# Deeper rotation and reordered turns in the routed-expert pipeline of a decoder layer kernel

A Trainium2 kernel in raw Bass, reviewed for correctness before it was run.

## The reference

~~~python
import numpy as np
import jax
import jax.numpy as jnp
def _softmax(x, axis=-1):
    return jax.nn.softmax(x, axis=axis)
def _gelu(x):
    return jax.nn.gelu(x, approximate=True)
def _silu(x):
    return jax.nn.silu(x)
def _sigmoid(x):
    return jax.nn.sigmoid(x)
def _layernorm(x, axis=-1, eps=1e-05):
    m = jnp.mean(x, axis=axis, keepdims=True)
    v = jnp.var(x, axis=axis, keepdims=True)
    return (x - m) / jnp.sqrt(v + eps)
def _scatter_add(tgt, idx, src, axis=0):
    return tgt.at[idx].add(src)
def _segment_sum(src, seg, n):
    return jax.ops.segment_sum(src, seg, n)
kernel_name = 'mk_decoder_preln_d1_seqx_r8_5b6403'
def setup_inputs(seed: int=0):
    np.random.seed(seed)
    _w = jnp.asarray
    def _rec_inputs():
        import jax
        import jax.numpy as jnp
        _rk = jax.random.key(seed)
        x = -0.0002928 + 1 * jax.random.normal(jax.random.fold_in(_rk, 1), (32, 128, 128), jnp.float32)
        _lenS = 128 - jax.random.randint(jax.random.fold_in(_rk, 7), (32,), 0, max(1, 128 // 4) + 1, jnp.int32)
        _lenS2 = 77 - jax.random.randint(jax.random.fold_in(_rk, 8), (32,), 0, max(1, 77 // 4) + 1, jnp.int32)
        _ctx_1024P = jax.random.normal(jax.random.fold_in(_rk, 11), (32, 16, 128), jnp.float32)
        _ctx_1024c = jax.random.dirichlet(jax.random.fold_in(_rk, 511), 0.3 * jnp.ones((16,), jnp.float32), (32, 77))
        _ctx_1024t = jnp.einsum('bsk,bkd->bsd', _ctx_1024c, _ctx_1024P)
        _ctx_1024t = _ctx_1024t * jax.lax.rsqrt(jnp.mean(jnp.square(_ctx_1024t)) + 1e-12) * 0.953939
        ctx_1024 = -1.39393e-06 + 0.999914 * (_ctx_1024t + 0.3 * jax.random.normal(jax.random.fold_in(_rk, 611), (32, 77, 128), jnp.float32))
        return (x, ctx_1024)
    x, ctx_1024 = _rec_inputs()
    def _L0_attn_setup():
        import jax, jax.numpy as jnp
        import numpy as np
        B, L, D, H = (2, 256, 128, 16)
        HD = D // H
        ROPE_BASE = 10000.0
        def _rope(x):
            seq, hd = (x.shape[2], x.shape[3])
            inv_freq = 1.0 / ROPE_BASE ** (jnp.arange(0, hd, 2, dtype=jnp.float32) / hd)
            freqs = jnp.arange(seq, dtype=jnp.float32)[:, None] * inv_freq
            cos = jnp.repeat(jnp.cos(freqs), 2, axis=-1)
            sin = jnp.repeat(jnp.sin(freqs), 2, axis=-1)
            xp = x.reshape(*x.shape[:-1], hd // 2, 2)
            x_rot = jnp.stack([-xp[..., 1], xp[..., 0]], axis=-1).reshape(x.shape)
            return x * cos + x_rot * sin
        key = jax.random.key(seed)
        ks = jax.random.split(key, 9)
        s = 1.0 / np.sqrt(D)
        mk = lambda k: jax.random.normal(k, (D, D), dtype=jnp.float32) * s
        return {'x': jax.random.normal(ks[0], (B, L, D), dtype=jnp.float32), 'Wq': mk(ks[1]), 'bq': jnp.zeros((D,), jnp.float32), 'Wk': mk(ks[2]), 'bk': jnp.zeros((D,), jnp.float32), 'Wv': mk(ks[3]), 'bv': jnp.zeros((D,), jnp.float32), 'Wp': mk(ks[4]), 'bp': jnp.zeros((D,), jnp.float32)}
    _L0_attn_all = _L0_attn_setup()
    _L0_attn_in = {k: v for k, v in _L0_attn_all.items() if k in ('Wq', 'bq', 'Wk', 'bk', 'Wv', 'bv', 'Wp', 'bp')}
    del _L0_attn_all
    def _L0_xattn_setup():
        import jax, jax.numpy as jnp
        import numpy as np
        D_MODEL = 128
        N_HEAD = 16
        D_K = D_MODEL // N_HEAD
        def _split_heads(x):
            B, S, _ = x.shape
            return x.reshape(B, S, N_HEAD, D_K).transpose(0, 2, 1, 3)
        key = jax.random.key(seed)
        ks = jax.random.split(key, 11)
        B, S = (2, 256)
        scale = 1.0 / np.sqrt(D_MODEL)
        inp = {'q': jax.random.normal(ks[0], (B, S, D_MODEL), jnp.float32), 'k': jax.random.normal(ks[1], (B, S, D_MODEL), jnp.float32), 'v': jax.random.normal(ks[2], (B, S, D_MODEL), jnp.float32), 'Wq': jax.random.normal(ks[3], (D_MODEL, D_MODEL), jnp.float32) * scale, 'bq': jnp.zeros((D_MODEL,), jnp.float32), 'Wk': jax.random.normal(ks[4], (D_MODEL, D_MODEL), jnp.float32) * scale, 'bk': jnp.zeros((D_MODEL,), jnp.float32), 'Wv': jax.random.normal(ks[5], (D_MODEL, D_MODEL), jnp.float32) * scale, 'bv': jnp.zeros((D_MODEL,), jnp.float32), 'Wo': jax.random.normal(ks[6], (D_MODEL, D_MODEL), jnp.float32) * scale, 'bo': jnp.zeros((D_MODEL,), jnp.float32)}
        return inp
    _L0_xattn_all = _L0_xattn_setup()
    _L0_xattn_in = {k: v for k, v in _L0_xattn_all.items() if k in ('Wq', 'bq', 'Wk', 'bk', 'Wv', 'bv', 'Wo', 'bo')}
    del _L0_xattn_all
    def _L0_ffn_setup():
        import jax, jax.numpy as jnp
        import numpy as np
        D = 128
        H = 512
        E = 8
        B = 2
        T = 256
        LN_EPS = 1e-05
        def _layer_norm(r, gamma, beta):
            mu = jnp.mean(r, axis=-1, keepdims=True)
            var = jnp.mean(jnp.square(r - mu), axis=-1, keepdims=True)
            return (r - mu) * jax.lax.rsqrt(var + LN_EPS) * gamma + beta
        key = jax.random.key(seed)
        ks = jax.random.split(key, 9)
        s_in = 1.0 / np.sqrt(D)
        s_hid = 1.0 / np.sqrt(H)
        x = jax.random.normal(ks[0], (B, T, D), dtype=jnp.float32)
        Wg = jax.random.uniform(ks[1], (D, E), jnp.float32, -s_in, s_in)
        bg = jax.random.uniform(ks[2], (E,), jnp.float32, -s_in, s_in)
        W1 = jax.random.uniform(ks[3], (E, D, H), jnp.float32, -s_in, s_in)
        b1 = jax.random.uniform(ks[4], (E, H), jnp.float32, -s_in, s_in)
        W2 = jax.random.uniform(ks[5], (E, H, D), jnp.float32, -s_hid, s_hid)
        b2 = jax.random.uniform(ks[6], (E, D), jnp.float32, -s_hid, s_hid)
        gamma = jnp.ones((D,), jnp.float32)
        beta = jnp.zeros((D,), jnp.float32)
        return {'x': x, 'Wg': Wg, 'bg': bg, 'W1': W1, 'b1': b1, 'W2': W2, 'b2': b2, 'gamma': gamma, 'beta': beta}
    _L0_ffn_all = _L0_ffn_setup()
    _L0_ffn_in = {k: v for k, v in _L0_ffn_all.items() if k in ('Wg', 'bg', 'W1', 'b1', 'W2', 'b2', 'gamma', 'beta')}
    del _L0_ffn_all
    return {'x': x, 'ctx_1024': ctx_1024, 'L0_attn_Wq': _L0_attn_in['Wq'], 'L0_attn_bq': _L0_attn_in['bq'], 'L0_attn_Wk': _L0_attn_in['Wk'], 'L0_attn_bk': _L0_attn_in['bk'], 'L0_attn_Wv': _L0_attn_in['Wv'], 'L0_attn_bv': _L0_attn_in['bv'], 'L0_attn_Wp': _L0_attn_in['Wp'], 'L0_attn_bp': _L0_attn_in['bp'], 'L0_xattn_Wq': _L0_xattn_in['Wq'], 'L0_xattn_bq': _L0_xattn_in['bq'], 'L0_xattn_Wk': _L0_xattn_in['Wk'], 'L0_xattn_bk': _L0_xattn_in['bk'], 'L0_xattn_Wv': _L0_xattn_in['Wv'], 'L0_xattn_bv': _L0_xattn_in['bv'], 'L0_xattn_Wo': _L0_xattn_in['Wo'], 'L0_xattn_bo': _L0_xattn_in['bo'], 'L0_ffn_Wg': _L0_ffn_in['Wg'], 'L0_ffn_bg': _L0_ffn_in['bg'], 'L0_ffn_W1': _L0_ffn_in['W1'], 'L0_ffn_b1': _L0_ffn_in['b1'], 'L0_ffn_W2': _L0_ffn_in['W2'], 'L0_ffn_b2': _L0_ffn_in['b2'], 'L0_ffn_gamma': _L0_ffn_in['gamma'], 'L0_ffn_beta': _L0_ffn_in['beta']}
def reference(x, ctx_1024, L0_attn_Wq, L0_attn_bq, L0_attn_Wk, L0_attn_bk, L0_attn_Wv, L0_attn_bv, L0_attn_Wp, L0_attn_bp, L0_xattn_Wq, L0_xattn_bq, L0_xattn_Wk, L0_xattn_bk, L0_xattn_Wv, L0_xattn_bv, L0_xattn_Wo, L0_xattn_bo, L0_ffn_Wg, L0_ffn_bg, L0_ffn_W1, L0_ffn_b1, L0_ffn_W2, L0_ffn_b2, L0_ffn_gamma, L0_ffn_beta):
    import jax
    import jax.numpy as jnp
    def _L0_attn_ref(x, Wq, bq, Wk, bk, Wv, bv, Wp, bp):
        import jax, jax.numpy as jnp
        import numpy as np
        B, L, D, H = (2, 256, 128, 16)
        HD = D // H
        ROPE_BASE = 10000.0
        def _rope(x):
            seq, hd = (x.shape[2], x.shape[3])
            inv_freq = 1.0 / ROPE_BASE ** (jnp.arange(0, hd, 2, dtype=jnp.float32) / hd)
            freqs = jnp.arange(seq, dtype=jnp.float32)[:, None] * inv_freq
            cos = jnp.repeat(jnp.cos(freqs), 2, axis=-1)
            sin = jnp.repeat(jnp.sin(freqs), 2, axis=-1)
            xp = x.reshape(*x.shape[:-1], hd // 2, 2)
            x_rot = jnp.stack([-xp[..., 1], xp[..., 0]], axis=-1).reshape(x.shape)
            return x * cos + x_rot * sin
        b, l, d = x.shape
        to_heads = lambda t: t.reshape(b, l, H, HD).transpose(0, 2, 1, 3)
        q = to_heads(x @ Wq + bq)
        k = to_heads(x @ Wk + bk)
        v = to_heads(x @ Wv + bv)
        q = _rope(q)
        k = _rope(k)
        scores = jnp.einsum('bhic,bhjc->bhij', q, k) / np.sqrt(HD)
        attn = jax.nn.softmax(scores, axis=-1)
        out = jnp.einsum('bhij,bhjc->bhic', attn, v)
        out = out.transpose(0, 2, 1, 3).reshape(b, l, d)
        return out @ Wp + bp
    def _L0_xattn_ref(q, k, v, Wq, bq, Wk, bk, Wv, bv, Wo, bo):
        import jax, jax.numpy as jnp
        import numpy as np
        D_MODEL = 128
        N_HEAD = 16
        D_K = D_MODEL // N_HEAD
        def _split_heads(x):
            B, S, _ = x.shape
            return x.reshape(B, S, N_HEAD, D_K).transpose(0, 2, 1, 3)
        qh = _split_heads(q @ Wq.T + bq)
        kh = _split_heads(k @ Wk.T + bk)
        vh = _split_heads(v @ Wv.T + bv)
        score = jnp.einsum('bhqd,bhkd->bhqk', qh, kh) / jnp.sqrt(jnp.float32(D_K))
        attn = jax.nn.softmax(score, axis=-1)
        out = jnp.einsum('bhqk,bhkd->bhqd', attn, vh)
        B, H, S, Dk = out.shape
        out = out.transpose(0, 2, 1, 3).reshape(B, S, H * Dk)
        return out @ Wo.T + bo
    def _L0_ffn_ref(x, Wg, bg, W1, b1, W2, b2, gamma, beta):
        import jax, jax.numpy as jnp
        import numpy as np
        D = 128
        H = 512
        E = 8
        B = 2
        T = 256
        LN_EPS = 1e-05
        def _layer_norm(r, gamma, beta):
            mu = jnp.mean(r, axis=-1, keepdims=True)
            var = jnp.mean(jnp.square(r - mu), axis=-1, keepdims=True)
            return (r - mu) * jax.lax.rsqrt(var + LN_EPS) * gamma + beta
        logits = jnp.einsum('btd,de->bte', x, Wg) + bg
        top2_vals, top2_idx = jax.lax.top_k(logits, 2)
        scores = jax.nn.softmax(top2_vals, axis=-1)
        onehot = jax.nn.one_hot(top2_idx, E, dtype=x.dtype)
        combine = jnp.einsum('btk,btke->bte', scores, onehot)
        h = jnp.einsum('btd,edh->bteh', x, W1) + b1[None, None]
        h = jax.nn.gelu(h, approximate=False)
        y = jnp.einsum('bteh,ehd->bted', h, W2) + b2[None, None]
        out = jnp.einsum('bted,bte->btd', y, combine)
        return _layer_norm(x + out, gamma, beta)
    x = x + _L0_attn_ref(_layernorm(x, axis=-1), L0_attn_Wq, L0_attn_bq, L0_attn_Wk, L0_attn_bk, L0_attn_Wv, L0_attn_bv, L0_attn_Wp, L0_attn_bp)
    x = x + _L0_xattn_ref(_layernorm(x, axis=-1), ctx_1024, ctx_1024, L0_xattn_Wq, L0_xattn_bq, L0_xattn_Wk, L0_xattn_bk, L0_xattn_Wv, L0_xattn_bv, L0_xattn_Wo, L0_xattn_bo)
    x = x + _L0_ffn_ref(_layernorm(x, axis=-1), L0_ffn_Wg, L0_ffn_bg, L0_ffn_W1, L0_ffn_b1, L0_ffn_W2, L0_ffn_b2, L0_ffn_gamma, L0_ffn_beta)
    return x
_drawn_inputs = setup_inputs
def setup_inputs(seed=0):
    import zlib
    import numpy as np
    out = dict(_drawn_inputs(seed))
    spreads = {'L0_attn_bq': (0.0, 0.561),
     'L0_attn_bk': (0.0, 0.639),
     'L0_attn_bv': (0.0, 0.1),
     'L0_attn_bp': (0.0, 0.1),
     'L0_xattn_bq': (0.0, 0.342),
     'L0_xattn_bk': (0.0, 0.8),
     'L0_xattn_bv': (0.0, 0.1),
     'L0_xattn_bo': (0.0, 0.1),
     'L0_ffn_gamma': (1.0, 0.2),
     'L0_ffn_beta': (0.0, 0.1)}
    factors = {'L0_ffn_bg': 3.588, 'L0_ffn_b1': 8.0, 'L0_ffn_b2': 6.479}
    for name, (base, spread) in spreads.items():
        noise = np.random.default_rng([zlib.crc32(name.encode()), seed]).standard_normal(out[name].shape)
        drawn = base * np.exp(spread * noise) if base else spread * noise
        out[name] = jnp.asarray(drawn.astype(out[name].dtype))
    for name, factor in factors.items():
        out[name] = (out[name] * factor).astype(out[name].dtype)
    return out
~~~

## The kernel before

This version passed the check below.

Parts that the change does not touch are left out, as marked.

~~~python
import concourse.bass as bass
from concourse import mybir
from contextlib import ExitStack
F32 = mybir.dt.float32
F16 = mybir.dt.float16
BF16 = mybir.dt.bfloat16
I32 = mybir.dt.int32
U32 = mybir.dt.uint32
ALU = mybir.AluOpType
ACT = mybir.ActivationFunctionType
AX = mybir.AxisListType
P = 128
SEQS, L, D, LC = 32, 128, 128, 77
H, HD = 16, 8
GS = 4
NG = SEQS // GS
TOK = GS * L
CTOK = GS * LC
NJ, NB = 4, 4
VW = 32
INST = 2 * GS
SCALE = 1.0 / 8.0 ** 0.5
EPS = 1e-5
E, HID = 8, 512
NTOK = SEQS * L
TOPK = 2
HC = HID // P
REGION = NTOK + P
NT = -(-((NTOK * TOPK) // P + E - 1) // 4) * 4
PAYW = D + 2
SPARE = E * REGION
YROWS = TOPK * NTOK
BACKGROUND = {
    (2, 1): [("x2t0", 1, "q2")], (2, 2): [("q20", 0, "q2")], (2, 3): [("gq20", 1, "q2")],
    (3, 0): [("xnt", 0, "next")], (3, 1): [("x2t1", 1, "q2")], (3, 2): [("q21", 0, "q2")], (3, 3): [("gq21", 1, "q2")],
    (4, 0): [("q", 0, "next"), ("rq", 1, "next")],
    (4, 1): [("k", 0, "next"), ("x2t2", 1, "q2")],
    (4, 2): [("rk", 1, "next"), ("q22", 0, "q2")],
    (4, 3): [("v", 0, "next"), ("gq22", 1, "q2")],
    (5, 0): [("gq0", 0, "next")], (5, 1): [("gq1", 0, "next"), ("x2t3", 1, "q2")],
    (5, 2): [("gq2", 1, "next"), ("q23", 0, "q2")], (5, 3): [("gq3", 0, "next"), ("gq23", 1, "q2")],
# ... lines 42 to 52 left out
NEXT_ITEMS = [it for t in range(2, 8) for j in range(NJ) for it in items_at(t, j, ("next",))]
TAIL_ITEMS = order_of((0, 1), lambda t: ("tail",))
PRO_ORDER = NEXT_ITEMS + order_of((0, 1), lambda t: ("own",))
BODY_ORDER = order_of((2, 3, 4, 5, 6, 7), lambda t: ("q2", "next", "x3")) + order_of((0, 1), lambda t: ("own", "tail"))
LAST_ORDER = order_of((2, 3, 4, 5, 6, 7), lambda t: ("q2", "x3")) + order_of((0, 1), lambda t: ("tail",))
class Phase:
# ... lines 59 to 61 left out
    def item(self, name):
# ... lines 63 to 65 left out
        body = sum(b == bank for _, b in BODY_ORDER)
        base = 0 if self.kind == "before" else self.g * body + before
        return bank, base + on_bank.index(name) + 1
    def kinds(self, t):
# ... lines 70 to 76 left out
def decoder_layer(nc, x, ctx_t, w_self, b_self, bp, w_cross, b_cross, bo, wg, bg, w1, b1, w2, b2,
# ... lines 78 to 80 left out
    with stack:
        def sb(name, shape, dt=F32):
            return stack.enter_context(nc.sbuf_tensor(name, shape, dt))
        def pb(name, shape, dt=F32):
            return stack.enter_context(nc.psum_tensor(name, shape, dt))
        def sem(name):
            return stack.enter_context(nc.semaphore(name))
        x_rows = x.rearrange("(g i) l d -> l g i d", i=GS)
        out_rows = out.rearrange("s l d -> l s d")
        routed = nc.dram_tensor("routed", (SPARE + P, PAYW), F32, kind="Internal").ap()
        expert_out = nc.dram_tensor("expert_out", (YROWS + P, D), F32, kind="Internal").ap()
# ... lines 92 to 158 left out
        xn3t = sb("xn3t", [P, TOK])
        pay = sb("pay", [P, GS, TOPK, PAYW])
        lg = sb("lg", [P, GS, E])
        top = sb("top", [P, GS, 8])
        topi = sb("topi", [P, GS, 8], U32)
        topf = sb("topf", [P, GS, TOPK])
        hot = sb("hot", [P, GS, TOPK, E])
        hotb = sb("hotb", [P, GS, E], BF16)
        gap = sb("gap", [P, GS])
# ... lines 168 to 173 left out
        slot = sb("slot", [P, GS, E])
        picked = sb("picked", [P, GS, TOPK, E])
        destf = sb("destf", [P, GS, TOPK])
        dest = sb("dest", [P, GS, TOPK], I32)
        w1s = sb("w1s", [P, E * HID])
        w2s = sb("w2s", [P, E * HID])
        b1s = sb("b1s", [P, E * HC])
        b2row = sb("b2row", [P, E * D])
        edges = sb("edges", [1, SEQS + NT])
        filler = sb("filler", [P, PAYW])
        counts = sb("counts", [1, E])
        countsi = sb("countsi", [1, E], I32)
        over = sb("over", [1, E, SEQS])
        tiles = sb("tiles", [1, 4, E])
        ones8 = sb("ones8", [1, E])
        isof = sb("isof", [1, 2, NT, E])
        tabf = sb("tabf", [1, 4, NT])
        tab = sb("tab", [1, 4, NT], I32)
        xr = sb("xr", [P, 4, PAYW])
        xt = sb("xt", [P, 2, P])
        hs = sb("hs", [P, 2, HID])
        ht = sb("ht", [P, 2, HC, P])
        ys = sb("ys", [P, 2, D])
        yw = sb("yw", [P, 2, D])
        FC = 8
        y2 = [v[:, :, :, :].rearrange("p i h c -> p (i h c)").rearrange("p (k n) -> p k n", k=TOPK) for v in (va, va2)]
        stf = sb("stf", [P, SEQS, 6])
        mvf = sb("mvf", [P, SEQS, 2])
        rsf = sb("rsf", [P, 2, SEQS])
        halff = sb("halff", [P, SEQS])
        gammar = sb("gammar", [P, D])
        betar = sb("betar", [P, D])
        S = [pb(f"S{i}", [P, 512]) for i in range(2)]
        ST = [pb(f"ST{i}", [P, 512]) for i in range(2)]
        AV = pb("AV", [P, 512])
        SM = pb("SM", [P, 512])
        W = [pb(f"W{i}", [P, 512]) for i in range(2)]
# ... lines 211 to 254 left out
        def sm_count(g, t, what, ended=False):
            c = {"maxima": -2, "sums": 3, "normed": 4, "projected": 5}[what] - (1 if ended else 0)
            if what == "maxima" and is_zero(g, t):
                c = 1
# ... lines 259 to 261 left out
        def nxt(g, t):
            return (g, t + 1) if t + 1 < INST else (g + 1, 0)
        def prv(g, gp, t):
            return (g, t - 1) if t else (gp, INST - 1)
        def is_first(ph, t):
            return ph.kind == "before" and t == 0
        def is_last(ph, t):
            return ph.kind == "after" and t == INST - 1
        def wait_alone(eng, s, value):
            if not isinstance(value, int):
                eng.compute_val(value)
            eng.wait_ge(s_const, 16 * len(CONSTS))
            eng.wait_ge(s, value)
        def group_of(kind, g, gp):
            return {"next": g + 1, "tail": gp}.get(kind, g)
        def expert_turns(eng, turn):
            for i in range(-2, 5):
                turn(0, i, lambda k, i=i: i + k >= 0)
            with eng.Fori(1, NT // 4 - 1) as m:
                for c in range(1, 5):
                    turn(m, c, lambda k: True)
            for i in range(NT - 3, NT + 1):
                turn(NT // 4 - 1, i - (NT - 4), lambda k, i=i: i + k < NT)
        def keys(t):
            return L if t < GS else LC
        def all_steps(eng, step):
            before = Phase("before", 0)
            for t in range(2):
                step(before, 0, None, t)
            with eng.Fori(0, NG - 1) as g:
                body = Phase("body", g)
                for t in range(2, INST):
                    step(body, g, None, t)
                for t in range(2):
                    step(body, g + 1, g, t)
            after = Phase("after", NG - 1)
            for t in range(2, INST):
                step(after, NG - 1, None, t)
            return after
        s_wts = sem("s_wts")
        s_cnt = sem("s_cnt")
        s_cnti = sem("s_cnti")
        s_fill = sem("s_fill")
        s_tabs = sem("s_tabs")
        s_tab = sem("s_tab")
        s_xr = [sem(f"s_xr{i}") for i in range(4)]
        s_xp = sem("s_xp")
        s_xt = sem("s_xt")
        s_h = sem("s_h")
        s_hs = sem("s_hs")
        s_hp = sem("s_hp")
        s_gelu = sem("s_gelu")
        s_y = sem("s_y")
        s_ys = sem("s_ys")
        s_yw = sem("s_yw")
        s_sc = [sem(f"s_sc{i}") for i in range(2)]
        s_xb = sem("s_xb")
        s_y2 = [sem(f"s_y2{i}") for i in range(2)]
        s_add = sem("s_add")
        s_rawf = sem("s_rawf")
        s_stf = sem("s_stf")
        s_rsf = sem("s_rsf")
        s_norm = sem("s_norm")
        s_rsfm = sem("s_rsfm")
        s_gam = sem("s_gam")
        s_fin = sem("s_fin")
        s_out = sem("s_out")
        CONSTS = (
            (wself[:, :, :], w_self), (bself[:, :], b_self), (idf[:, :], ident), (cosb[:, :], cos_t),
            (sinb[:, :], sin_t), (selq[:, :, :, :], sel_q), (selk[:, :, :, :], sel_k),
            (idb[:, :], ident_bf), (onesr[:, :, :], ones_rows), (wcross[:, :, :], w_cross),
# ... lines 333 to 339 left out
        SET_STEPS = 10
        block = stack.enter_context(nc.Block())
        @block.sync
        def _(sp):
# ... lines 344 to 348 left out
            for e in range(E):
                at = slice(e * HID, (e + 1) * HID)
                sp.dma_start(w1s[:, at], w1[e, :, :]).then_inc(s_wts, 16)
                sp.dma_start(w2s[:, at].rearrange("p (c d) -> p c d", d=D),
                             w2[e, :, :].rearrange("(c p) d -> p c d", p=P)).then_inc(s_wts, 16)
            def keep(g):
                sp.wait_ge(s_xn2, done(g, INST - 1))
                at = bass.ds(g * (GS * D), GS * D)
                sp.dma_start(x2all[:, at], x2g[:, :, :].rearrange("p i d -> p (i d)")).then_inc(s_keep, 16)
                sp.dma_start(xn3all[:, at].rearrange("p (i d) -> p i d", d=D), pay[:, :, 0, 0:D]).then_inc(s_keep, 16)
            with sp.Fori(0, NG - 1) as g:
                sp.wait_ge(s_xfree, g + 1)
                sp.dma_start(xin[:, :, :], x_rows[:, bass.ds(g + 1, 1), :, :].rearrange("l a i d -> l (a i) d")).then_inc(s_x, 16)
                sp.wait_ge(s_q2hi, g * GS + 1)
                sp.dma_start(ctxb[:, :], ctx_t[:, bass.ds((g + 1) * CTOK, CTOK)]).then_inc(s_ctx, 16)
                keep(g)
            keep(NG - 1)
            sp.wait_ge(s_scat, 16)
            sp.dma_start(routed[SPARE:SPARE + P, :], filler[:, :]).then_inc(s_fill, 16)
            sp.wait_ge(s_cnti, 1)
            for e in range(E):
                c = sp.value_load(countsi[0:1, e:e + 1], min_val=0, max_val=NTOK)
                sp.dma_start(routed[bass.ds(c + e * REGION, P), :], filler[:, :]).then_inc(s_fill, 16)
            sp.wait_ge(s_fill, 16 * (E + 1))
            sp.wait_ge(s_scat, 16 * NG * GS * TOPK + 16)
            sp.wait_ge(s_tab, 1)
            def load(m, c):
                row = sp.value_load(tab[0:1, 1, bass.ds(m * 4 + c, 1)], min_val=0, max_val=SPARE)
                sp.dma_start(xr[:, c, :], routed[bass.ds(row, P), :]).then_inc(s_xr[c], 16)
            for c in range(4):
                load(0, c)
            with sp.Fori(1, NT // 4) as m:
                for c in range(4):
                    sp.wait_ge(s_sc[c % 2], m * 32 - 16 + 16 * (c // 2))
                    load(m, c)
            for k in range(2):
                sp.wait_ge(s_sc[k], 16 * NT // 2)
            for n in range(SEQS // FC):
                if n >= 2:
                    sp.wait_ge(s_add, 2 * (n - 1))
                for k in range(TOPK):
                    r0 = k * NTOK + n * FC * L
                    sp.dma_start(y2[n % 2][:, k, :].rearrange("p (s d) -> p s d", d=D),
                                 expert_out[r0:r0 + FC * L, :].rearrange("(s p) d -> p s d", p=P)).then_inc(s_y2[n % 2], 16)
            for n in range(SEQS // FC):
                sp.wait_ge(s_fin, n + 1)
                sp.dma_start(out_rows[:, n * FC:(n + 1) * FC, :],
                             x2all[:, n * FC * D:(n + 1) * FC * D].rearrange("p (s d) -> p s d", d=D)).then_inc(s_out, 16)
            sp.wait_ge(s_out, 16 * (SEQS // FC))
        @block.tensor
        def _(pe):
            mm = nc.tensor.matmul
            tr = nc.tensor.transpose
            pe.wait_ge(s_const, 16 * len(CONSTS))
            pe.wait_ge(s_set, SET_STEPS)
            pe.wait_ge(s_bvb, 2)
            mm(S[0][:, 0:D], bvb[:, 0, :], wself[:, 5, :], start=True, stop=True).then_inc(s_cbp, 1)
            mm(S[1][:, 0:D], bvb[:, 1, :], wcross[:, 3, :], start=True, stop=True).then_inc(s_cbp, 1)
            pe.wait_ge(s_cb, 2)
            def scores(ph, g, t, j):
# ... lines 409 to 458 left out
            def small(what, g, t, ended=False):
# ... lines 460 to 462 left out
                if what == "maxima":
                    pe.wait_ge(s_nmp, done(g, t))
                    tr(SMb, nmp[:, :, :].rearrange("p j c -> p (j c)"), idb[:, :]).then_inc(s_sm, 1)
                elif what == "sums":
                    pe.wait_ge(s_ot, done(g, t))
# ... lines 468 to 470 left out
                elif what == "normed":
                    tr(SM[:, 0:L], onorm[:, :, :].rearrange("p h c -> p (h c)"), idf[:, :]).then_inc(s_sm, 1)
                else:
                    w = wself[:, 5, :] if t < GS else wcross[:, 3, :]
                    mm(SM[:, 0:D], onormt[:, :], w, start=True, stop=True).then_inc(s_sm, 1)
            def work(ph, g, name):
                bank, c = ph.item(name)
# ... lines 478 to 534 left out
                else:
                    pe.wait_ge(s_hot, g + 1)
                    hb = hotb[:, :, :]
                    mm(w[:, 0:GS * E], upperb[:, :], hb.rearrange("p i e -> p (i e)"), start=True, stop=False)
                    for i in range(1, GS):
                        mm(w[:, i * E:GS * E], onesb[:, :], hb[:, 0:GS - i, :].rearrange("p i e -> p (i e)"),
                           start=False, stop=False)
                    for i in range(GS):
                        last = mm(w[:, i * E:(i + 1) * E], onesb[:, :], seenb[:, :], start=False, stop=(i == GS - 1))
                last.then_inc(s_w[bank], 1)
            def step(ph, g, gp, t):
# ... lines 546 to 565 left out
            for k in ("sums", "normed", "projected"):
                small(k, NG - 1, INST - 1, ended=True)
            for name, _ in TAIL_ITEMS:
                work(after, NG - 1, name)
            pe.wait_ge(s_pay, NG)
            pe.wait_ge(s_max, NG * INST * NJ)
            mm(S[0][:, 0:E], onesb[:, :], seenb[:, :], start=True, stop=True).then_inc(s_cnt, 1)
            pe.wait_ge(s_tab, 1)
            pe.wait_ge(s_wts, 16 * 2 * E)
            def expert_of(n):
                return pe.value_load(tab[0:1, 0, bass.ds(n, 1)], min_val=0, max_val=(E - 1) * HID)
            def turn(m, c, has):
                e1 = expert_of(m * 4 + c + 1) if has(1) else None
                e2 = expert_of(m * 4 + c - 1) if has(-1) else None
                if has(1):
                    n, k = m * 4 + c + 1, (c + 1) % 2
                    pe.wait_ge(s_xt, n + 1)
                    if has(-1):
                        pe.wait_ge(s_hs, n - 1)
                    mm(S[k][:, :], xt[:, k, :], w1s[:, bass.ds(e1, HID)], start=True, stop=True).then_inc(s_h, 1)
                if has(0):
                    n, k = m * 4 + c, c % 2
                    pe.wait_ge(s_hs, n + 1)
                    if has(-2):
                        pe.wait_ge(s_gelu, n - 1)
                    for q in range(HC):
                        last = tr(ST[k][:, q * P:(q + 1) * P], hs[:, k, q * P:(q + 1) * P], idf[:, :])
                    last.then_inc(s_hp, 1)
                if has(-1):
                    n, k = m * 4 + c - 1, (c - 1) % 2
                    pe.wait_ge(s_gelu, n + 1)
                    if has(-3):
                        pe.wait_ge(s_ys, n - 1)
                    for q in range(HC):
                        last = mm((AV, SM)[k][:, 0:D], ht[:, k, q, :], w2s[:, bass.ds(e2 + q * D, D)],
                                  start=(q == 0), stop=(q == HC - 1))
                    last.then_inc(s_y, 1)
                if has(2):
                    n, k = m * 4 + c + 2, (c + 2) % 2
                    pe.wait_ge(s_xr[(c + 2) % 4], (m + (c + 2) // 4) * 16 + 16)
                    if has(0):
                        pe.wait_ge(s_xt, n - 1)
                    tr(W[k][:, 0:P], xr[:, (c + 2) % 4, 0:D], idf[:, :]).then_inc(s_xp, 1)
            expert_turns(pe, turn)
        @block.scalar
        def _(act):
            act.wait_ge(s_const, 16 * len(CONSTS))
            act.wait_ge(s_set, SET_STEPS)
            def move(dst, src, s, **kw):
                act.activation(dst, src, ACT.Copy).then_inc(s, 1)
            def exps(g, t, j):
                act.wait_ge(s_st, done(g, t, NJ, j))
                if not is_zero(g, t):
                    act.wait_ge(s_av, done(g, t, NJ, j) - NJ)
                n = keys(t)
                act.activation(prob[0:n, j, :], ST[j % 2][0:n, :], ACT.Exp, scale=SCALE).then_inc(s_exp, 1)
            def small(what, g, t, ended=False):
                act.wait_ge(s_sm, sm_count(g, t, what, ended))
                if what == "maxima":
                    move(nmt[:, :], SMb, s_smf)
                else:
                    move(onormt[:, :], SM[:, 0:L], s_smf)
            def sums_out(g, t):
# ... lines 629 to 659 left out
            def step(ph, g, gp, t):
                if not is_first(ph, t):
                    sums_out(*prv(g, gp, t))
                for j in range(NJ):
                    exps(g, t, j)
                    if j == 1 and not is_first(ph, t):
                        small("normed", *prv(g, gp, t))
                    if j == 2 and t == 1 and gp is not None:
                        act.wait_ge(s_gap, gp + 1)
                        act.activation(gexp[:, :], gap[:, :], ACT.Exp).then_inc(s_gexp, 1)
# ... lines 670 to 675 left out
                work(before, 0, name)
            small("maxima", 0, 0)
            after = all_steps(act, step)
            sums_out(NG - 1, INST - 1)
            small("normed", NG - 1, INST - 1, ended=True)
            for name, _ in TAIL_ITEMS:
                work(after, NG - 1, name)
            act.wait_ge(s_gap, NG)
            act.activation(gexp[:, :], gap[:, :], ACT.Exp).then_inc(s_gexp, 1)
            act.wait_ge(s_tab, 1)
            def turn(m, c, has):
                if has(0):
                    n, k = m * 4 + c, c % 2
                    b = act.value_load(tab[0:1, 2, bass.ds(n, 1)], min_val=0, max_val=(E - 1) * HC)
                    act.wait_ge(s_hp, n + 1)
                    if has(-2):
                        act.wait_ge(s_y, n - 1)
                    for q in range(HC):
                        last = act.activation(ht[:, k, q, :], ST[k][:, q * P:(q + 1) * P], ACT.Gelu,
                                              bias=b1s[:, bass.ds(b + q, 1)])
                    last.then_inc(s_gelu, 1)
            expert_turns(act, turn)
            for i in range(SEQS):
                if i % FC == 0:
                    act.wait_ge(s_rsf, 3 * (i // FC + 1))
# ... lines 701 to 703 left out
        def _(dve):
            V = nc.vector
            dve.wait_ge(s_const, 16 * len(CONSTS))
            dve.wait_ge(s_set, SET_STEPS)
            V.tensor_scalar(bvb[:, 0, :], idf[:, :], 0.0, bself[:, 4:5], ALU.mult, ALU.add).then_inc(s_bvb, 1)
            V.tensor_scalar(bvb[:, 1, :], idf[:, :], 0.0, bcross[:, 2:3], ALU.mult, ALU.add).then_inc(s_bvb, 1)
            dve.wait_ge(s_cbp, 2)
            V.tensor_tensor(cself[:, :], S[0][:, 0:D], bprow[:, :], ALU.add).then_inc(s_cb, 1)
# ... lines 712 to 719 left out
            def maxima(g, t, j):
                n = keys(t)
                dve.wait_ge(s_S, done(g, t, NJ, j))
                V.tensor_reduce(nm[:, j, :], S[j % 2][:, 0:NB * n].rearrange("p (b k) -> p b k", b=NB),
                                AX.X, ALU.max, negate=True).then_inc(s_max, 1)
            def maxima_parts(g, t, last=None):
                dve.wait_ge(s_max, done(g, t, NJ, NJ - 1))
                if last:
# ... lines 728 to 731 left out
            def norm_rows(g, t, ended=False):
# ... lines 733 to 736 left out
                V.tensor_tensor(onorm[:, :, :], o[:, :, 0:HD],
                                rden[:, :].unsqueeze(2).to_broadcast([P, H, HD]), ALU.mult).then_inc(s_smf, 1)
            def residual(g, t, ended=False):
                dve.wait_ge(s_sm, sm_count(g, t, "projected", ended))
# ... lines 741 to 744 left out
                else:
                    if t == GS:
                        dve.wait_ge(s_keep, g * 32 + 16)
                    row, more = x2g[:, i, :], x1c[:, i, :]
                V.tensor_tensor(row, SM[:, 0:D], more, ALU.add).then_inc(s_smf, 1)
                wait_alone(dve, s_smf, sm_count(g, t, "projected", ended))
                V.bn_stats(st2[:, :], row).then_inc(s_raw2, 1)
                if not is_zero(g, t):
                    wait_alone(dve, s_xn2, done(g, t) - 1)
                wait_alone(dve, s_raw2, done(g, t))
                V.bn_aggr(mv2[:, :], st2[:, :]).then_inc(s_x1, 1)
            def work(ph, g, name):
# ... lines 757 to 759 left out
                if name in ("q", "rq", "k", "rk"):
# ... lines 761 to 763 left out
                    V.scalar_tensor_tensor(
                        to[:, n // 2, :].rearrange("p (i l) -> p i l", i=GS), w3, bself[:, n:n + 1],
                        table[:, :].unsqueeze(1).to_broadcast([P, GS, L]), ALU.add, ALU.mult).then_inc(s_wf[bank], 1)
                elif name in ("gk0", "gk1", "gk2", "gk3"):
                    dve.wait_ge(s_w[bank], c)
# ... lines 769 to 781 left out
            CHOOSE, PLACE = 7 + 2 * GS, 5
            def choose(g, w, bank, c):
                n = 0
                def did(ins, wait=True):
                    nonlocal n
                    ins.then_inc(s_route, 1)
# ... lines 788 to 806 left out
                did(V.tensor_copy(pay[:, :, 0, D], gw0[:, :]), wait=False)
                did(V.tensor_tensor(pay[:, :, 1, D], gexp[:, :], gw0[:, :], ALU.mult), wait=False)
                did(V.tensor_copy(pay[:, :, :, D + 1].bitcast(I32), rowid[:, bass.ds(g * GS, GS), :]), wait=False)
                assert n == CHOOSE
            def place(g, w, bank, c):
# ... lines 812 to 867 left out
            did(V.tensor_reduce(tiles[:, 0, :], over[:, :, :], AX.X, ALU.add))
            did(V.tensor_tensor_scan(tiles[:, 1, :], ones8[:, :], tiles[:, 0, :], 0.0, ALU.mult, ALU.add))
            did(V.tensor_tensor(tiles[:, 2, :], tiles[:, 1, :], tiles[:, 0, :], ALU.subtract))
            did(V.scalar_tensor_tensor(tiles[:, 3, :], tiles[:, 2, :], -float(P), etab[0:1, 0, :], ALU.mult, ALU.add))
            number = edges[:, SEQS:SEQS + NT].unsqueeze(2).to_broadcast([1, NT, E])
            for k in range(2):
                did(V.tensor_tensor(isof[:, k, :, :], number,
                                    tiles[:, 2 - k, :].unsqueeze(1).to_broadcast([1, NT, E]), ALU.is_ge))
            did(V.tensor_tensor(isof[:, 0, :, :], isof[:, 0, :, :], isof[:, 1, :, :], ALU.subtract))
            did(V.tensor_reduce(tabf[:, 3, :], isof[:, 0, :, :], AX.X, ALU.add))
            did(V.tensor_tensor(isof[:, 1, :, :], isof[:, 0, :, :],
                                tiles[:, 3, :].unsqueeze(1).to_broadcast([1, NT, E]), ALU.mult))
            did(V.tensor_reduce(tabf[:, 1, :], isof[:, 1, :, :], AX.X, ALU.add))
            did(V.tensor_tensor(isof[:, 1, :, :], isof[:, 0, :, :],
                                etab[0:1, 1, :].unsqueeze(1).to_broadcast([1, NT, E]), ALU.mult))
            did(V.tensor_reduce(tabf[:, 2, :], isof[:, 1, :, :], AX.X, ALU.add))
            did(V.tensor_scalar(tabf[:, 0, :], edges[:, SEQS:SEQS + NT], float(P), -float(SPARE), ALU.mult, ALU.add))
            did(V.tensor_tensor(tabf[:, 0, :], tabf[:, 0, :], tabf[:, 3, :], ALU.mult))
            did(V.tensor_tensor(tabf[:, 0, :], tabf[:, 0, :], tabf[:, 1, :], ALU.add))
            did(V.tensor_scalar(tabf[:, 1, :], tabf[:, 0, :], float(SPARE), None, ALU.add))
            did(V.tensor_scalar(tabf[:, 0, :], tabf[:, 2, :], float(HID), None, ALU.mult))
            did(V.tensor_scalar(tabf[:, 3, :], tabf[:, 2, :], float(D), None, ALU.mult))
            did(V.tensor_scalar(tabf[:, 2, :], tabf[:, 2, :], float(HC), None, ALU.mult))
            V.tensor_copy(tab[:, :, :], tabf[:, :, :]).then_inc(s_tab, 1)
            dve.wait_ge(s_tab, 1)
            def turn(m, c, has):
                if has(2):
                    n, k = m * 4 + c + 2, (c + 2) % 2
                    dve.wait_ge(s_xp, n + 1)
                    if has(0):
                        dve.wait_ge(s_h, n - 1)
                    V.tensor_copy(xt[:, k, :], W[k][:, 0:P]).then_inc(s_xt, 1)
                if has(1):
                    n, k = m * 4 + c + 1, (c + 1) % 2
                    dve.wait_ge(s_h, n + 1)
                    if has(-1):
                        dve.wait_ge(s_hp, n - 1)
                    V.tensor_copy(hs[:, k, :], S[k][:, :]).then_inc(s_hs, 1)
                if has(-1):
                    n, k = m * 4 + c - 1, (c - 1) % 2
                    e = dve.value_load(tab[0:1, 3, bass.ds(n, 1)], min_val=0, max_val=(E - 1) * D)
                    dve.wait_ge(s_y, n + 1)
                    if has(-3):
                        dve.wait_ge(s_yw, n - 1)
                    V.tensor_tensor(ys[:, k, :], (AV, SM)[k][:, 0:D], b2row[:, bass.ds(e, D)], ALU.add).then_inc(s_ys, 1)
            expert_turns(dve, turn)
            def chunk_sums(n):
                at = slice(n * FC * D, (n + 1) * FC * D)
                dve.wait_ge(s_y2[n % 2], 16 * TOPK * (n // 2 + 1))
                for k in range(TOPK):
                    V.tensor_tensor(xn3all[:, at], xn3all[:, at], y2[n % 2][:, k, :], ALU.add).then_inc(s_add, 1)
                    dve.wait_ge(s_add, TOPK * n + k + 1)
                for i in range(n * FC, (n + 1) * FC):
                    V.bn_stats(stf[:, i, :], xn3all[:, i * D:(i + 1) * D]).then_inc(s_rawf, 1)
# ... lines 922 to 924 left out
            def chunk_out(n):
# ... lines 926 to 928 left out
                r3 = xn3all[:, at].rearrange("p (s d) -> p s d", d=D)
                V.tensor_tensor(r3, r3, gammar[:, :].unsqueeze(1).to_broadcast([P, FC, D]), ALU.mult).then_inc(s_gam, 1)
                dve.wait_ge(s_gam, n + 1)
                V.tensor_tensor(x2all[:, at], xn3all[:, at], x2all[:, at], ALU.add).then_inc(s_fin, 1)
# ... lines 933 to 938 left out
        def _(pool):
            G = nc.gpsimd
# ... lines 941 to 954 left out
            def norm_group(g):
                wait_alone(pool, s_st1, g * GS + GS)
                G.tensor_scalar(ve1[:, :], mv1[:, :, 1], EPS, None, ALU.add).then_inc(s_nrm1, 1)
                wait_alone(pool, s_nrm1, g * 2 + 1)
                G.tensor_tensor(rs1[:, :], ve1[:, :], half[:, :], ALU.pow).then_inc(s_nrm1, 1)
                wait_alone(pool, s_nrm1, g * 2 + 2)
                for i in range(GS):
                    G.tensor_scalar(xn1[:, i, :], xin[:, i, :], mv1[:, i, 0:1], rs1[:, i:i + 1],
                                    ALU.subtract, ALU.mult).then_inc(s_xn1, 1)
            def add_bias(g):
                G.tensor_tensor(xc[:, :, :], xin[:, :, :], cself[:, :].unsqueeze(1).to_broadcast([P, GS, D]),
                                ALU.add).then_inc(s_xfree, 1)
            def parts(g, k):
# ... lines 968 to 971 left out
                wait_alone(pool, s_sum, s0 + 1)
                G.tensor_scalar(rhi[:, k, :], rsum[:, k, :], 1.0, None, ALU.mult).then_inc(s_sum, 1)
                wait_alone(pool, s_sum, s0 + 2)
                G.tensor_tensor(rlo[:, k, :], rsum[:, k, :], rhi[:, k, :], ALU.subtract).then_inc(s_parts, 1)
# ... lines 976 to 978 left out
            def norm_instance(g, t):
                i = t % GS
                wait_alone(pool, s_x1, done(g, t))
                G.tensor_scalar(ve2[:, :], mv2[:, 1:2], EPS, None, ALU.add).then_inc(s_nrm2, 1)
                wait_alone(pool, s_nrm2, g * (2 * INST) + 2 * t + 1)
                G.tensor_tensor(rs2[:, :], ve2[:, :], half[:, 0:1], ALU.pow).then_inc(s_nrm2, 1)
                wait_alone(pool, s_nrm2, g * (2 * INST) + 2 * t + 2)
                if t < GS:
                    G.tensor_tensor(x1c[:, i, :], x1[:, i, :], ccross[:, :], ALU.add)
                    G.tensor_scalar(xn2[:, i, :], x1[:, i, :], mv2[:, 0:1], rs2[:, :],
                                    ALU.subtract, ALU.mult).then_inc(s_xn2, 1)
                else:
                    if i == 0:
                        wait_alone(pool, s_scat, g * (16 * GS * TOPK) + 16)
                        wait_alone(pool, s_keep, g * 32 + 16)
                    for k in range(TOPK):
                        last = G.tensor_scalar(pay[:, i, k, 0:D], x2g[:, i, :], mv2[:, 0:1], rs2[:, :],
                                               ALU.subtract, ALU.mult)
                    last.then_inc(s_xn2, 1)
            def scatter(g):
                wait_alone(pool, s_pay, g + 1)
                wait_alone(pool, s_xn2, done(g, INST - 1))
                for i in range(GS):
                    for k in range(TOPK):
                        pool.indirect_dma_start(
                            out=routed, out_offset=bass.IndirectOffsetOnAxis(ap=dest[:, i, k:k + 1].bitcast(U32), axis=0),
                            in_=pay[:, i, k, :], in_offset=None).then_inc(s_scat, 16)
            def step(ph, g, gp, t):
                if ph.kind == "body" and t == 3:
# ... lines 1008 to 1010 left out
                if ph.kind == "body":
# ... lines 1012 to 1014 left out
                    if t == 5:
                        add_bias(g + 1)
                if t == 1 and gp is not None:
                    scatter(gp)
            before = Phase("before", 0)
# ... lines 1020 to 1022 left out
            for k in range(2):
                parts(0, k)
            all_steps(pool, step)
            norm_instance(NG - 1, INST - 1)
            scatter(NG - 1)
            pool.wait_ge(s_keep, 32 * NG + 16)
            wait_alone(pool, s_fill, 16 * (E + 1))
            for n in range(SEQS // FC):
                r = x2all[:, n * FC * D:(n + 1) * FC * D].rearrange("p (s d) -> p s d", d=D)
                G.tensor_tensor(r, r, betar[:, :].unsqueeze(1).to_broadcast([P, FC, D]), ALU.add).then_inc(s_xb, 1)
            def turn(m, c, has):
                if has(-1):
                    n, k, r = m * 4 + c - 1, (c - 1) % 2, (c - 1) % 4
                    wait_alone(pool, s_ys, n + 1)
                    if has(-3):
                        wait_alone(pool, s_sc[k], (m * 2 + (c - 1) // 2) * 16)
                    G.tensor_scalar(yw[:, k, :], ys[:, k, :], xr[:, r, D:D + 1], None, ALU.mult).then_inc(s_yw, 1)
                    wait_alone(pool, s_yw, n + 1)
                    pool.indirect_dma_start(
                        out=expert_out, out_offset=bass.IndirectOffsetOnAxis(ap=xr[:, r, D + 1:D + 2].bitcast(U32), axis=0),
                        in_=yw[:, k, :], in_offset=None, bounds_check=YROWS - 1, oob_is_err=False).then_inc(s_sc[k], 16)
            expert_turns(pool, turn)
            for n in range(SEQS // FC):
                at = slice(n * FC, (n + 1) * FC)
                wait_alone(pool, s_stf, (n + 1) * FC)
                G.tensor_scalar(rsf[:, 1, at], mvf[:, at, 1], EPS, None, ALU.add).then_inc(s_rsf, 1)
                wait_alone(pool, s_rsf, 3 * n + 1)
                G.tensor_tensor(rsf[:, 0, at], rsf[:, 1, at], halff[:, at], ALU.pow).then_inc(s_rsf, 1)
                wait_alone(pool, s_rsf, 3 * n + 2)
                G.tensor_tensor(rsf[:, 1, at], mvf[:, at, 0], rsf[:, 0, at], ALU.mult).then_inc(s_rsfm, 1)
                wait_alone(pool, s_rsfm, n + 1)
                G.tensor_scalar(rsf[:, 1, at], rsf[:, 1, at], -1.0, None, ALU.mult).then_inc(s_rsf, 1)
ARRAYS = ("x", "ctx_t", "w_self", "b_self", "bp", "w_cross", "b_cross", "bo", "wg", "bg", "w1", "b1", "w2", "b2",
          "gamma", "beta", "cos_t", "sin_t", "sel_q", "sel_k", "ones_rows", "ident", "ident_bf", "upper", "ebase",
          "row_id", "tile_edge", "fill")
def layout(inputs):
    import numpy as np
    g = {k: np.asarray(v) for k, v in inputs.items()}
    bf16 = mybir.dt.np(BF16)
# ... lines 1062 to 1077 left out
    inv = (np.float32(1.0) / np.float32(10000.0) ** (np.arange(0, HD, 2, dtype=np.float32) / np.float32(HD))).astype(np.float32)
    freq = np.arange(L, dtype=np.float32)[:, None] * inv
    pairs = (np.arange(D) % HD) // 2
    sign = np.where(np.arange(D) % 2, 1.0, -1.0).astype(np.float32)
# ... lines 1082 to 1108 left out
def kernel(**inputs):
# ... lines 1110 to 1114 left out
    args = [nc.dram_tensor(n, a.shape, _mybir.dt.from_np(a.dtype), kind="ExternalInput").ap() for n, a in arrays.items()]
    args.append(nc.dram_tensor("out", (SEQS, L, D), F32, kind="ExternalOutput").ap())
# ... lines 1117 to 1119 left out
~~~

## The change

The expert phase now rotates over eight row tiles instead of four, so gathers from `routed` run further ahead, and four weighted output tiles may be scattering at once instead of two. The eight-slot `xr` takes over the space of `prob`, which the attention phase has finished with, so SBUF use falls. Within a turn the tensor engine now issues the hidden-state transposes first, then the next input transpose, then the two matmul stages, to shorten its waits. Loop splits, slot indices and semaphore targets are expressed in `ROUND`.

~~~diff
--- before.py
+++ after.py
@@ -25,9 +25,10 @@
 NTOK = SEQS * L
 TOPK = 2
 HC = HID // P
 REGION = NTOK + P
-NT = -(-((NTOK * TOPK) // P + E - 1) // 4) * 4
+ROUND = 8
+NT = -(-((NTOK * TOPK) // P + E - 1) // ROUND) * ROUND
 PAYW = D + 2
 SPARE = E * REGION
 YROWS = TOPK * NTOK
 BACKGROUND = {
@@ -188,14 +189,14 @@
         ones8 = sb("ones8", [1, E])
         isof = sb("isof", [1, 2, NT, E])
         tabf = sb("tabf", [1, 4, NT])
         tab = sb("tab", [1, 4, NT], I32)
-        xr = sb("xr", [P, 4, PAYW])
+        xr = prob[:, :, :].rearrange("p j c -> p (j c)")[:, 0:ROUND * PAYW].rearrange("p (r c) -> p r c", c=PAYW)
         xt = sb("xt", [P, 2, P])
         hs = sb("hs", [P, 2, HID])
         ht = sb("ht", [P, 2, HC, P])
         ys = sb("ys", [P, 2, D])
-        yw = sb("yw", [P, 2, D])
+        yw = sb("yw", [P, 4, D])
         FC = 8
         y2 = [v[:, :, :, :].rearrange("p i h c -> p (i h c)").rearrange("p (k n) -> p k n", k=TOPK) for v in (va, va2)]
         stf = sb("stf", [P, SEQS, 6])
         mvf = sb("mvf", [P, SEQS, 2])
@@ -274,15 +275,15 @@
             eng.wait_ge(s, value)
         def group_of(kind, g, gp):
             return {"next": g + 1, "tail": gp}.get(kind, g)
         def expert_turns(eng, turn):
-            for i in range(-2, 5):
+            for i in range(-2, ROUND + 1):
                 turn(0, i, lambda k, i=i: i + k >= 0)
-            with eng.Fori(1, NT // 4 - 1) as m:
-                for c in range(1, 5):
+            with eng.Fori(1, NT // ROUND - 1) as m:
+                for c in range(1, ROUND + 1):
                     turn(m, c, lambda k: True)
-            for i in range(NT - 3, NT + 1):
-                turn(NT // 4 - 1, i - (NT - 4), lambda k, i=i: i + k < NT)
+            for c in range(1, ROUND + 1):
+                turn(NT // ROUND - 1, c, lambda k, c=c: NT - ROUND + c + k < NT)
         def keys(t):
             return L if t < GS else LC
         def all_steps(eng, step):
             before = Phase("before", 0)
@@ -303,9 +304,9 @@
         s_cnti = sem("s_cnti")
         s_fill = sem("s_fill")
         s_tabs = sem("s_tabs")
         s_tab = sem("s_tab")
-        s_xr = [sem(f"s_xr{i}") for i in range(4)]
+        s_xr = [sem(f"s_xr{i}") for i in range(ROUND)]
         s_xp = sem("s_xp")
         s_xt = sem("s_xt")
         s_h = sem("s_h")
         s_hs = sem("s_hs")
@@ -313,9 +314,9 @@
         s_gelu = sem("s_gelu")
         s_y = sem("s_y")
         s_ys = sem("s_ys")
         s_yw = sem("s_yw")
-        s_sc = [sem(f"s_sc{i}") for i in range(2)]
+        s_sc = [sem(f"s_sc{i}") for i in range(4)]
         s_xb = sem("s_xb")
         s_y2 = [sem(f"s_y2{i}") for i in range(2)]
         s_add = sem("s_add")
         s_rawf = sem("s_rawf")
@@ -372,18 +373,18 @@
             sp.wait_ge(s_fill, 16 * (E + 1))
             sp.wait_ge(s_scat, 16 * NG * GS * TOPK + 16)
             sp.wait_ge(s_tab, 1)
             def load(m, c):
-                row = sp.value_load(tab[0:1, 1, bass.ds(m * 4 + c, 1)], min_val=0, max_val=SPARE)
+                row = sp.value_load(tab[0:1, 1, bass.ds(m * ROUND + c, 1)], min_val=0, max_val=SPARE)
                 sp.dma_start(xr[:, c, :], routed[bass.ds(row, P), :]).then_inc(s_xr[c], 16)
-            for c in range(4):
+            for c in range(ROUND):
                 load(0, c)
-            with sp.Fori(1, NT // 4) as m:
-                for c in range(4):
-                    sp.wait_ge(s_sc[c % 2], m * 32 - 16 + 16 * (c // 2))
+            with sp.Fori(1, NT // ROUND) as m:
+                for c in range(ROUND):
+                    sp.wait_ge(s_sc[c % 4], m * 32 - 16 + 16 * (c // 4))
                     load(m, c)
-            for k in range(2):
-                sp.wait_ge(s_sc[k], 16 * NT // 2)
+            for k in range(4):
+                sp.wait_ge(s_sc[k], 16 * NT // 4)
             for n in range(SEQS // FC):
                 if n >= 2:
                     sp.wait_ge(s_add, 2 * (n - 1))
                 for k in range(TOPK):
@@ -574,39 +575,39 @@
             pe.wait_ge(s_wts, 16 * 2 * E)
             def expert_of(n):
                 return pe.value_load(tab[0:1, 0, bass.ds(n, 1)], min_val=0, max_val=(E - 1) * HID)
             def turn(m, c, has):
-                e1 = expert_of(m * 4 + c + 1) if has(1) else None
-                e2 = expert_of(m * 4 + c - 1) if has(-1) else None
-                if has(1):
-                    n, k = m * 4 + c + 1, (c + 1) % 2
-                    pe.wait_ge(s_xt, n + 1)
-                    if has(-1):
-                        pe.wait_ge(s_hs, n - 1)
-                    mm(S[k][:, :], xt[:, k, :], w1s[:, bass.ds(e1, HID)], start=True, stop=True).then_inc(s_h, 1)
+                e1 = expert_of(m * ROUND + c + 1) if has(1) else None
+                e2 = expert_of(m * ROUND + c - 1) if has(-1) else None
                 if has(0):
-                    n, k = m * 4 + c, c % 2
+                    n, k = m * ROUND + c, c % 2
                     pe.wait_ge(s_hs, n + 1)
                     if has(-2):
                         pe.wait_ge(s_gelu, n - 1)
                     for q in range(HC):
                         last = tr(ST[k][:, q * P:(q + 1) * P], hs[:, k, q * P:(q + 1) * P], idf[:, :])
                     last.then_inc(s_hp, 1)
+                if has(2):
+                    n, k, r = m * ROUND + c + 2, (c + 2) % 2, (c + 2) % ROUND
+                    pe.wait_ge(s_xr[r], (m + (c + 2) // ROUND) * 16 + 16)
+                    if has(0):
+                        pe.wait_ge(s_xt, n - 1)
+                    tr(W[k][:, 0:P], xr[:, r, 0:D], idf[:, :]).then_inc(s_xp, 1)
+                if has(1):
+                    n, k = m * ROUND + c + 1, (c + 1) % 2
+                    pe.wait_ge(s_xt, n + 1)
+                    if has(-1):
+                        pe.wait_ge(s_hs, n - 1)
+                    mm(S[k][:, :], xt[:, k, :], w1s[:, bass.ds(e1, HID)], start=True, stop=True).then_inc(s_h, 1)
                 if has(-1):
-                    n, k = m * 4 + c - 1, (c - 1) % 2
+                    n, k = m * ROUND + c - 1, (c - 1) % 2
                     pe.wait_ge(s_gelu, n + 1)
                     if has(-3):
                         pe.wait_ge(s_ys, n - 1)
                     for q in range(HC):
                         last = mm((AV, SM)[k][:, 0:D], ht[:, k, q, :], w2s[:, bass.ds(e2 + q * D, D)],
                                   start=(q == 0), stop=(q == HC - 1))
                     last.then_inc(s_y, 1)
-                if has(2):
-                    n, k = m * 4 + c + 2, (c + 2) % 2
-                    pe.wait_ge(s_xr[(c + 2) % 4], (m + (c + 2) // 4) * 16 + 16)
-                    if has(0):
-                        pe.wait_ge(s_xt, n - 1)
-                    tr(W[k][:, 0:P], xr[:, (c + 2) % 4, 0:D], idf[:, :]).then_inc(s_xp, 1)
             expert_turns(pe, turn)
         @block.scalar
         def _(act):
             act.wait_ge(s_const, 16 * len(CONSTS))
@@ -684,9 +685,9 @@
             act.activation(gexp[:, :], gap[:, :], ACT.Exp).then_inc(s_gexp, 1)
             act.wait_ge(s_tab, 1)
             def turn(m, c, has):
                 if has(0):
-                    n, k = m * 4 + c, c % 2
+                    n, k = m * ROUND + c, c % 2
                     b = act.value_load(tab[0:1, 2, bass.ds(n, 1)], min_val=0, max_val=(E - 1) * HC)
                     act.wait_ge(s_hp, n + 1)
                     if has(-2):
                         act.wait_ge(s_y, n - 1)
@@ -891,21 +892,21 @@
             V.tensor_copy(tab[:, :, :], tabf[:, :, :]).then_inc(s_tab, 1)
             dve.wait_ge(s_tab, 1)
             def turn(m, c, has):
                 if has(2):
-                    n, k = m * 4 + c + 2, (c + 2) % 2
+                    n, k = m * ROUND + c + 2, (c + 2) % 2
                     dve.wait_ge(s_xp, n + 1)
                     if has(0):
                         dve.wait_ge(s_h, n - 1)
                     V.tensor_copy(xt[:, k, :], W[k][:, 0:P]).then_inc(s_xt, 1)
                 if has(1):
-                    n, k = m * 4 + c + 1, (c + 1) % 2
+                    n, k = m * ROUND + c + 1, (c + 1) % 2
                     dve.wait_ge(s_h, n + 1)
                     if has(-1):
                         dve.wait_ge(s_hp, n - 1)
                     V.tensor_copy(hs[:, k, :], S[k][:, :]).then_inc(s_hs, 1)
                 if has(-1):
-                    n, k = m * 4 + c - 1, (c - 1) % 2
+                    n, k = m * ROUND + c - 1, (c - 1) % 2
                     e = dve.value_load(tab[0:1, 3, bass.ds(n, 1)], min_val=0, max_val=(E - 1) * D)
                     dve.wait_ge(s_y, n + 1)
                     if has(-3):
                         dve.wait_ge(s_yw, n - 1)
@@ -1031,13 +1032,13 @@
                 r = x2all[:, n * FC * D:(n + 1) * FC * D].rearrange("p (s d) -> p s d", d=D)
                 G.tensor_tensor(r, r, betar[:, :].unsqueeze(1).to_broadcast([P, FC, D]), ALU.add).then_inc(s_xb, 1)
             def turn(m, c, has):
                 if has(-1):
-                    n, k, r = m * 4 + c - 1, (c - 1) % 2, (c - 1) % 4
+                    n, k, r = m * ROUND + c - 1, (c - 1) % 4, (c - 1) % ROUND
                     wait_alone(pool, s_ys, n + 1)
-                    if has(-3):
-                        wait_alone(pool, s_sc[k], (m * 2 + (c - 1) // 2) * 16)
-                    G.tensor_scalar(yw[:, k, :], ys[:, k, :], xr[:, r, D:D + 1], None, ALU.mult).then_inc(s_yw, 1)
+                    if has(-5):
+                        wait_alone(pool, s_sc[k], (m * 2 + (c - 1) // 4) * 16)
+                    G.tensor_scalar(yw[:, k, :], ys[:, (c - 1) % 2, :], xr[:, r, D:D + 1], None, ALU.mult).then_inc(s_yw, 1)
                     wait_alone(pool, s_yw, n + 1)
                     pool.indirect_dma_start(
                         out=expert_out, out_offset=bass.IndirectOffsetOnAxis(ap=xr[:, r, D + 1:D + 2].bitcast(U32), axis=0),
                         in_=yw[:, k, :], in_offset=None, bounds_check=YROWS - 1, oob_is_err=False).then_inc(s_sc[k], 16)
~~~

## The check

The check is the build for the chip, then a run in the instruction-level simulator with its race detector on. The run must end, and the outputs must be finite and agree with the reference within bounds. The ways it can end:

A. it passes
B. a data race: two accesses to the same memory (SBUF, PSUM or DRAM) that nothing orders, a PSUM bank conflict among them
C. a semaphore race: a wait that different increments can meet, or an increment or clear that is not ordered with a wait and can change what the wait sees
D. deadlock or hang: instructions wait on each other for ever, whether the build finds the cycle, the simulator stops, or the run times out
E. NaN or inf turns up in an output or on the way
F. wrong values: finite, but they differ from the reference by more than the check allows
G. a read of memory that was never written or still holds another tile's data, or an access out of bounds
H. the build refuses the kernel: no space, an operand or instruction that the hardware rules do not allow, or a check of the builder such as low-precision accumulation
I. the chip stops the program with an error

## The review, before the run

**Trip counts.** `(NTOK * TOPK) // P + E - 1` is 71, so `NT` is 72 under both roundings. The prologue covers turns -2..8. `Fori(1, NT // ROUND - 1)` gives m = 1..7, turns 9..64. The epilogue covers 65..72. No turn is missing or repeated. The last turn still runs `has(-1)` for n = 71, since 64 + 8 - 1 < 72. ROUND is a multiple of 4, so `c % 2` and `c % 4` agree with n.

**`xr` slots.** Slot c is reloaded after `sp.wait_ge(s_sc[c % 4], m * 32 - 16 + 16 * (c // 4))`. The previous tenant is n' = (m-1)*8 + c, which is scatter number n'//4 + 1 on its semaphore. Sixteen times that is 32m - 16 + 16(c//4), an exact match. That scatter follows the pool's two reads of `xr`. It also follows the PE transpose through `s_xp`, `s_xt`, `s_h`, `s_hs`, `s_hp`, `s_gelu`, `s_y`, `s_ys` and `s_yw`. The PE wait `(m + (c + 2) // ROUND) * 16 + 16` equals 16 times the load number for n = m*8 + c + 2. Each `s_xr[r]` has one load in flight.

**`yw` and `s_sc`.** `has(-5)` is false for n = 0..3 and true from n = 4. The wait `(m * 2 + (c - 1) // 4) * 16` is 16 * (n//4), so all earlier scatters on that semaphore are done. No two DMAs share one semaphore in flight. The final wait is 16*72//4 = 288 = 16*18, and each of the four semaphores gets 18 scatters. `ys` still alternates by two, with `dve.wait_ge(s_yw, n - 1)` protecting it.

**PE reorder, turn i.**
- T(i) needs hs(i), which comes from DVE turn i-1.
- X(i+2) needs xt(i), from DVE turn i-2.
- M1(i+1) needs xt(i+1), from DVE turn i-1, fed by X(i+1) in PE turn i-1.
- M2(i-1) needs gelu(i-1), fed by T(i-1) in PE turn i-1.

DVE turn i needs X(i+2), M1(i+1) and M2(i-1) from PE turn i, none of which needs DVE turn i. There is no cycle. Load n waits for scatter n-8, well behind, and the first eight loads wait for none.

**PSUM.** Each bank keeps its direct guard: `s_hs` for `S`, `s_gelu` for `ST`, `s_ys` for `AV`/`SM`, `s_xt` for `W`. X(1) now precedes M1(0). The old position added only an `s_xt` wait on DVE, and the earlier users of `W` are already behind `s_pay` and `s_tab`.

**`prob` alias, the place of least trust.** Its declaration is not shown. `prob[0:n, j, :]` takes a 512-wide `ST` tile for NJ = 4, so a row has 2048 elements and 8*130 = 1040 fit. The type must be fp32, or the fp32 load on the sync queue would be a cast, which the Trainium skill page "DMA: Bandwidth & Descriptors" allows only from GpSimd. `va` is loaded from fp32 DRAM through `y2` with no bitcast. If `prob` meets `va` as a matmul operand, it is fp32 too.

The first loads follow `s_tab` and the full `s_scat` count. The last scatter depends on the last `s_xn2`, and so on the residual, the projection and the final AV matmuls that read `prob`. All attention accesses are therefore ordered ahead.

**DRAM.** Scatters of neighbouring tiles were already unordered with two in flight. Real destination rows are distinct, and filler rows should fall outside `bounds_check=YROWS - 1`.

**Resources.** SBUF drops by 2080 bytes per partition and gains 1024. Six semaphores are added. PE value loads about double, which could strain registers if they were never reused. The attention loops already build many more register expressions per body, so reuse is likely.

**Numerics.** The arithmetic per tile is unchanged.

Chances: A 86%, B 4%, C 2%, D 1%, E 0.5%, F 1%, G 0.5%, H 4.5%, I 0.5%.

Forecast: A

## The result

The version passed the check.

## Which parts matter

Each of these was run through the same check:

- the change without its part at lines 317 to 385 (from `s_sc = [sem(f"s_sc{i}") for i in range(2)]`) of the kernel before: was refused by the build ("IndexError: list index out of range /   line 939, in decoder_layer: @block.gpsimd /   line 1045, in _: expert_turns(pool, turn)")
- the change without its part at lines 578 to 608 (from `e1 = expert_of(m * 4 + c + 1) if has(1) else None`) of the kernel before: deadlocked ("DeadlockException: Deadlock detected! / simulate(): machine quiescent with 5 timeline(s) still parked — deadlock: /   core 0 I-2997: parked on SemWait { wait: SyncWait { sync_type: semaphore, id: 149, ant_name: Some("s_xr0"), wait_mode: sem_ge_imm, wait_value: Some(48), wait_reg: None }, receive_overhead_ns: 12 }")
- the change without its part at lines 901 to 1039 (from `n, k = m * 4 + c + 1, (c + 1) % 2`) of the kernel before: failed with a data race ("RaceCondition: Single-core race (core 0) / READ(prob) without proper synchronization with prior op WRITE(prob) that updates s_xr0 to 32, but this READ only waited on s_xr0 >= 16. The prior op is SDMA packets on HWDGE queue of SP (qSPDynamicHW) engines 0,1,2,3,4,5,6,7,8,9,10,11,12,13,14,15 (#88 on engine 0). / Prior Instruction I-411 :  SP DMACopy out=[dt.float32@prob_set:[[2048, 128], [1, 130]], R64[SP_bcreg0_lo:SP_bcreg0_hi]] in=[dt.float32@routed_set:R[SP_tmp_409][[130, 128], [1, 130]], R64[SP_bcreg0_lo:SP_bcreg0_hi]] queue=qSPDynamicHW mode=Copy oob_i")

## Why

The eight-slot rotation holds because the slot indices, semaphores and counts move together, to `ROUND` for the row tiles and to four for the output tiles. The turn code keeps the waits that separate one tenant of a buffer from the next.

**`xr` slots.** The sync engine reloads slot c after `sp.wait_ge(s_sc[c % 4], m * 32 - 16 + 16 * (c // 4))`. For load n = 8m + c, the former tenant is tile 8(m-1) + c. Its scatter brings `s_sc[c % 4]` to exactly that value. Load 8 needs 16, which is scatter 0. Load 15 needs 32 on `s_sc[3]`, which is scatter 7. Had `c // 2` been kept, loads 14 and 15 would each ask for 64, the scatter of the very tile being loaded, and that could never come (not run).

The run without the DVE and pool part shows the slot index at work. The old pool line takes `(c - 1) % 4`, so tile 4 reads slot 0. Load 8 into slot 0 is released once `s_sc[0]` reaches 16. The tensor engine's chain up to tile 4 has waited for `s_xr[0]` at 16 only. The detector reports just that: a write that "updates s_xr0 to 32" and a read that waited on 16. That the reader is the pool at tile 4 follows from this count; the printed part of the message names neither.

**Tensor engine.** It waits with `pe.wait_ge(s_xr[r], (m + (c + 2) // ROUND) * 16 + 16)`. In the run without that part, the old line uses `% 4` and `// 4`. In prologue turn 6 (m = 0, c = 6) it asks for `s_xr[0]` at 48, the value in the message. That is the third load of slot 0, load 16.

On the sync engine, load 14 comes first and waits for scatter 6. Scatter 6 needs the output matmul of tile 6, which the tensor engine issues in turn 7. The tensor engine stands in turn 6, so neither can move.

**Output tiles.** `yw` has four slots, and from tile 4 the pool waits for `(m * 2 + (c - 1) // 4) * 16`, which is 16 times n // 4. Every earlier scatter on that semaphore has then landed, so each has one scatter in flight. At the end `16 * NT // 4` is 288, matching 18 scatters each. With `s_sc` left at two entries, together with the sync engine's old loads, the build stops with an IndexError under `expert_turns(pool, turn)`.

**Order inside a turn.** In PE turn i, the transpose of tile i, the input transpose of i+2 and the matmul of i+1 wait at latest for DVE turn i-1. The output matmul of i-1 waits for a gelu fed by the previous PE turn. No stage needs DVE turn i, and each reload waits for the scatter eight tiles back, so the new order closes no cycle. Each bank keeps its guard, such as `pe.wait_ge(s_xt, n - 1)` for `W`.

**The shared space.** The race message prints the load's destination as float32 with a partition step of 2048. So `prob` is float32, eight rows of 130 fit, and no casting DMA arises. The first loads stand behind `sp.wait_ge(s_scat, 16 * NG * GS * TOPK + 16)` and `s_tab`. The `s_cnt` matmul that starts the table comes after all attention matmuls in tensor-engine order.

**Not settled.** No run separates the reorder from the index change, and none keeps the old separate `xr`. Some attention lines are left out, so the alias's freedom from races rests on the passing run as well as on the chain above. No run shows whether the change is faster.

## On a chip

No run on a chip is shown, so DMA timing and any speed gain remain open. The Trainium skill page on DMA warns that two DMAs in flight on one semaphore can satisfy a wait before the earlier data has landed. By the counts above, each semaphore of `s_xr` and `s_sc` has at most one DMA in flight, so the code avoids that hazard on them.

## The review in hindsight

The forecast was right. The deciding step was matching `m * 32 - 16 + 16 * (c // 4)` to the scatter of the slot's former tenant, together with the tensor engine's load count. Of the two runs that failed in simulation, one broke at the tensor engine's load count and the other at the pool's slot index.

The review gave least trust to `prob`, and argued its type indirectly from a DMA rule and from `va`, with a condition attached. That was fair with the declaration left out. The race message later printed the type and row length outright, and they agree.

The cycle analysis of the reordered turn also holds, though no run tests that reorder alone. The 4.5% on a build refusal, for which the review named register use, was a reasonable remainder; the build passed.

## What to carry to other kernels

When a rotation grows deeper, list every engine that derives a slot, a semaphore index or a wait value from the old depth, and recompute each for the first and second reuse of every slot. A consumer left at the old depth can deadlock, by waiting for a load that needs its own progress. It can also race, by reading a slot whose reload it never waited for. Where a wait is for one DMA while others may be in flight, give each DMA in flight its own semaphore, and check that the final count waited for equals 16 times the number of transfers on it.
